# A change to a kernel

A Trainium2 kernel in raw Bass. Each change is traced through the code before it is run; then its result is given, and at the end why.

## The inputs

From the reference program:

~~~python
kernel_name = 'mk_adj_resnorm_d1_adj_r2_22cf1c'
_drawn_inputs = setup_inputs
def setup_inputs(seed: int=0):
    np.random.seed(seed)
    _w = jnp.asarray
    def _rec_inputs():
        import jax
        import jax.numpy as jnp
        _gk = jax.random.key(seed)
        x = -0.0005207 + 1.001 * jax.random.normal(jax.random.fold_in(_gk, 1), (8192, 128), jnp.float32)
        _w = (1.0 + jnp.arange(8192, dtype=jnp.float32)) ** (-0.5)
        _w = _w / _w.mean()
        _pij = jnp.clip(0.00195312 * _w[:, None] * _w[None, :], 0.0, 1.0)
        _a = jax.random.uniform(jax.random.fold_in(_gk, 2), (8192, 8192)) < _pij
        adj = _a.astype(jnp.int32)
        return (x, adj)
    x, adj = _rec_inputs()
    def _L0_gnn_setup():
        import jax, jax.numpy as jnp
        import numpy as np
        N = 4096
        D_IN = 128
        D_OUT = 128
        NEG_INF = -9000000000000000.0
        key = jax.random.key(seed)
        k1, k2, k3, k4 = jax.random.split(key, 4)
        node_features = jax.random.normal(k1, (N, D_IN), dtype=jnp.float32)
        adjacency_matrix = jax.random.randint(k2, (N, N), 0, 2, dtype=jnp.int32)
        W = jax.random.normal(k3, (D_OUT, D_IN), dtype=jnp.float32) / np.sqrt(D_IN)
        b_W = jnp.zeros((D_OUT,), dtype=jnp.float32)
        a_vec = jax.random.normal(k4, (2 * D_OUT,), dtype=jnp.float32) / np.sqrt(2 * D_OUT)
        b_a = jnp.zeros((1,), dtype=jnp.float32)
        return {'node_features': node_features, 'adjacency_matrix': adjacency_matrix, 'W': W, 'b_W': b_W, 'a_vec': a_vec, 'b_a': b_a}
    _L0_gnn_all = _L0_gnn_setup()
    _L0_gnn_in = {k: v for k, v in _L0_gnn_all.items() if k in ('W', 'b_W', 'a_vec', 'b_a')}
    del _L0_gnn_all
    return {'x': x, 'adj': adj, 'L0_gnn_W': _L0_gnn_in['W'], 'L0_gnn_b_W': _L0_gnn_in['b_W'], 'L0_gnn_a_vec': _L0_gnn_in['a_vec'], 'L0_gnn_b_a': _L0_gnn_in['b_a']}
def setup_inputs(seed=0):
    import zlib
    import numpy as np
    out = dict(_drawn_inputs(seed))
    spreads = {'L0_gnn_b_W': (0.0, 0.1)}
    factors = {}
    for name, (base, spread) in spreads.items():
        noise = np.random.default_rng([zlib.crc32(name.encode()), seed]).standard_normal(out[name].shape)
        drawn = base * np.exp(spread * noise) if base else spread * noise
        out[name] = jnp.asarray(drawn.astype(out[name].dtype))
    for name, factor in factors.items():
        out[name] = (out[name] * factor).astype(out[name].dtype)
    return out
~~~

## The kernel

This version passes the check below. Lines that stand in the diff are not repeated here, as marked.

~~~python
import concourse.bass as bass
from concourse import mybir
from concourse.alu_op_type import AluOpType as ALU
from contextlib import ExitStack
P = 128
F32, F16, U8, U32, I8 = (mybir.dt.float32, mybir.dt.float16, mybir.dt.uint8, mybir.dt.uint32, mybir.dt.int8)
I32, F8 = mybir.dt.int32, mybir.dt.float8e4
ACT = mybir.ActivationFunctionType
AX = mybir.AxisListType
RMAX = bass.bass_isa.ReduceOp.max
# ... lines 11 to 16 stand in the diff
NEG_SCALE = 0.5
# ... lines 18 to 24 stand in the diff
    NB = QC // P
    KT = NB * 4
    BLOCKS = N // P
    PAIRS = BLOCKS // 2
    SLAB = 2
    SLABS = 2
    SC = SLAB * QC
    SW = SC // 4
    RING = 4
    DA = D + 1
    DS = D + 2
    MV = 2 * DA
    ctx = ExitStack()
    with ctx:
        def sb(name, shape, dt):
            return ctx.enter_context(nc.sbuf_tensor(name, shape, dt))
# ... lines 41 to 59 stand in the diff
        u_row = sb("u_row", [P, 8, BLOCKS], F32)
        ident = sb("ident", [P, P], F32)
        ones = sb("ones", [P, P], F32)
# ... lines 63 to 86 stand in the diff
        acc = lambda u, m: psum[:, 2 * u + m, 0:MV]
        ps_xt = lambda g: psum[:, g % 2, :]
        ps_h = lambda g: psum[:, 2 + 2 * (g % 2):4 + 2 * (g % 2), :].rearrange("p a (b n) -> p (a b) n", b=2)
        ps_small = psum[:, 6, :]
        ps_mean = psum[:, 7, 0:D]
        adj_in = [sem(f"adj_in{r}") for r in range(RING)]
# ... lines 93 to 106 stand in the diff
        adj_rows = adj.rearrange("(r s i) (q n) -> q i r s n", s=SLAB, i=32, q=Q)
        s_tiles = s_lin.rearrange("w (q b c k) -> w q c b k", q=Q, b=NB, c=32)
        def quad(q):
            return slice(32 * q, 32 * q + 32)
        def at_least(eng, semaphore, value, first):
            if not first or value > 0:
                eng.wait_ge(semaphore, value)
        def carry(eng):
            eng.sem_inc(carried[eng.engine], 1)
        @block.sync
        def _(sp):
            def slab_in(pair, i, first):
                slab = pair * 4 + i
                if not first:
                    sp.wait_ge(edge_done, slab - RING + 1)
                for q in range(Q):
                    sp.dma_start(adj_ring[quad(q), i, :].rearrange("p (s n) -> p s n", s=SLAB),
                                 adj_rows[q, :, bass.ds(slab, 1), :, :].rearrange("i r s n -> i (r s) n")).then_inc(adj_in[i], 16)
            for q in range(Q):
# ... lines 126 to 133 stand in the diff
        @block.gpsimd
# ... lines 135 to 165 stand in the diff
            for u in range(2):
                pool.wait_ge(out_done[u], PAIRS * 16)
        @block.scalar
        def _(act):
            act.dma_start(w_sb[:], w_in).then_inc(wts_in, 16)
            act.dma_start(a_col[:], a_vec.rearrange("(c o) -> o c", c=2), allow_slow_non_contiguous=True).then_inc(wts_in, 16)
            act.dma_start(bw_col[:], b_w.rearrange("(o c) -> o c", c=1), allow_slow_non_contiguous=True).then_inc(wts_in, 16)
            act.dma_start(bias_row[0:1, 0:D], b_w.rearrange("(c o) -> c o", c=1)).then_inc(wts_in, 16)
            act.dma_start(ba_sb[:], b_a.rearrange("(c o) -> c o", c=1)).then_inc(wts_in, 16)
            for g in range(NB):
                act.wait_ge(xt_ps, g + 1)
# ... lines 177 to 183 stand in the diff
            act.wait_ge(s_out, 2 * Q * 16)
            for q in range(Q):
                act.dma_start(s2_row[quad(q), :], s_lin[1:2, q * QC:(q + 1) * QC].to_broadcast([32, QC])).then_inc(s2_row_in, 16)
            act.dma_start(s1_lin[:], s_lin[0].rearrange("(h s i) -> s h i", h=2, i=32)).then_inc(s1_lin_in, 16)
            act.dma_start(s1_blk[:], s_lin[0].rearrange("(n p) -> n p", p=P)).then_inc(s1_lin_in, 16)
# ... lines 189 to 203 stand in the diff
                slab = blk * SLABS + sl
                at_least(act, code_done, slab - 1, first)
                for s in range(SLAB):
# ... lines 207 to 212 stand in the diff
            def load_x(blk, u, first):
# ... lines 214 to 242 stand in the diff
            pe.wait_ge(wts_in, 5 * 16)
            nc.tensor.transpose(ps_small[:, 0:D], w_sb[:], ident[:]).then_inc(wt_ps, 1)
            nc.tensor.matmul(ps_mean[:, 0:2], w_sb[:], a_col[:], start=True, stop=True).then_inc(wt_ps, 1)
            nc.tensor.matmul(ps_mean[0:1, 64:66], bw_col[:], a_col[:], start=True, stop=True).then_inc(wt_ps, 1)
            pe.wait_ge(bias_sb, 1)
            pe.wait_ge(wt_sb, 3)
            nc.tensor.matmul(ps_small[:, 256:256 + DS], ones[0:1, :], bias_row[:], start=True, stop=True).then_inc(bias_ps, 1)
            pe.wait_ge(x_in, Q * 16)
            def turn_x(g):
                if g >= 2:
                    pe.wait_ge(xt_sb, g - 1)
                for k in range(4):
                    last = nc.tensor.transpose(ps_xt(g)[:, k * P:(k + 1) * P], x_all[:, g, k, :], ident[:])
                last.then_inc(xt_ps, 1)
            turn_x(0)
            for g in range(NB):
                if g + 1 < NB:
                    turn_x(g + 1)
                pe.wait_ge(xt_sb, g + 1)
                if g >= 2:
                    pe.wait_ge(h_sb, g - 1)
                for k in range(4):
                    last = nc.tensor.matmul(ps_h(g)[:, k, 0:DS], xt[:, g % 2, k * P:(k + 1) * P], wt[:], start=True, stop=True)
# ... lines 266 to 288 stand in the diff
                                                start=(t == 0), stop=(t == KT - 1))
                last.then_inc(acc_done, 1)
            for u in range(2):
                block_sums(0, u, True)
            with pe.Fori(1, PAIRS) as pair:
                for u in range(2):
                    block_sums(pair, u, False)
        @block.vector
        def _(dve):
            dve.wait_ge(wt_ps, 3)
            nc.vector.tensor_copy(wt[:, 0:D], ps_small[:, 0:D]).then_inc(wt_sb, 1)
            nc.vector.tensor_copy(wt[:, D:DS], ps_mean[:, 0:2]).then_inc(wt_sb, 1)
            nc.vector.tensor_scalar(bias_row[0:1, D:D + 1], ps_mean[0:1, 64:65], ba_sb[0:1, 0:1], None, ALU.add).then_inc(bias_sb, 1)
            nc.vector.tensor_copy(bias_row[0:1, D + 1:DS], ps_mean[0:1, 65:66]).then_inc(wt_sb, 1)
            dve.wait_ge(bias_ps, 1)
            nc.vector.tensor_copy(bias_all[:], ps_small[:, 256:256 + DS]).then_inc(bias_sb, 1)
# ... lines 305 to 321 stand in the diff
            nc.vector.tensor_reduce(tops[:, 2:3], tops[:, 4:4 + NB], AX.X, ALU.max).then_inc(vchain, 1)
            dve.wait_ge(top_red, 1)
            nc.vector.tensor_scalar(v_col[:, 0, :], s_col[:, 1, :], top_all[:, 0:1], None, ALU.subtract).then_inc(v_arg, 1)
# ... lines 325 to 426 stand in the diff
    import concourse.bacc as _bacc
    from concourse import mybir as _mybir
    from concourse.bass_utils import run_bass_kernel_spmd as _run
    nc = _bacc.Bacc("TRN2", target_bir_lowering=False, num_devices=1)
    arrays, args = {}, []
    for name in _INS:
        a = _np.ascontiguousarray(inputs[name])
        arrays[f"in_{name}"] = a
        args.append(nc.dram_tensor(f"in_{name}", a.shape, _mybir.dt.from_np(a.dtype), kind="ExternalInput").ap())
    n, d = inputs["x"].shape
    out = nc.dram_tensor("out_0", (n, d), _mybir.dt.float32, kind="ExternalOutput").ap()
    s_lin = nc.dram_tensor("s_lin", (2, n), _mybir.dt.float32, kind="Internal").ap()
    gat_kernel(nc, *args, out, s_lin)
    r = _run(nc, [arrays], core_ids=[0])
    return r.results[0]["out_0"]
~~~

## The check

Each version is built for the chip and then run in the instruction-level simulator with its race detector on. The run must end, and the outputs must be finite and agree with the reference within bounds. A version can fail by a data race, a semaphore race, a deadlock, NaN or inf, wrong values, a read of memory that it has not written, or a refusal by the build. The simulator fills memory that was never written with NaN and refuses most reads of bytes that still belong to an earlier tile.

## Change 1, to the kernel above

~~~diff
--- before.py
+++ after.py
@@ -11,6 +11,7 @@
 D = 128
 Q = 4
 SLOPE = 0.2
+HEAD = 12
 EPS = 1e-5
 EDGE = 0x78
 POS, NEG = 0x38, 0x40
@@ -18,7 +19,8 @@
 WORD = 0x01010101
 W_TOP = 2.0 ** 15
 TINY = 1e-30
-TAIL_STEPS = 7
+POOL_STEPS = 5
+TAIL_STEPS = 2
 def gat_kernel(nc, x, adj, w_in, b_w, a_vec, b_a, out, s_lin):
     N = x.shape[0]
     QC = N // Q
@@ -41,19 +43,22 @@
         def sem(name):
             return ctx.enter_context(nc.semaphore(name))
         adj_ring = sb("adj_ring", [P, RING, SC], I32)
-        work = sb("work", [P, 4 * KT * P // 4 + 2 * SW], U32)
+        mask_words = sb("mask_words", [P, KT * P], U32)
+        turned = sb("turned", [P, 2, SW], U32)
         w_parts = sb("w_parts", [P, KT, 2, MV], F16)
         s2_row = sb("s2_row", [P, QC], F32)
         edge = sb("edge", [P, 2, SC], U8)
         sign = sb("sign", [P, 2, SC], I8)
         scaled = sb("scaled", [P, 2, MV], F32)
         both = sb("both", [P, 2, MV], F32)
-        num = sb("num", [P, 2, DA], F32)
+        num = sb("num", [P, 2, D], F32)
         x_blk = sb("x_blk", [P, 2, D], F32)
         y_blk = sb("y_blk", [P, 2, D], F32)
         o_blk = sb("o_blk", [P, 2, D], F32)
         h_mean = sb("h_mean", [P, D], F32)
-        rden = sb("rden", [P, 2, 4], F32)
+        den = sb("den", [P, 2, 4], F32)
+        rest = sb("rest", [P, 2, D], F32)
+        minus_half = sb("minus_half", [P, 1], F32)
         stats = sb("stats", [P, 2, 6], F32)
         mv = sb("mv", [P, 2, 4], F32)
         s1_stripe = sb("s1_stripe", [P, N // 32], F32)
@@ -63,24 +68,22 @@
         a_col = sb("a_col", [P, 2], F32)
         bw_col = sb("bw_col", [P, 1], F32)
         ba_sb = sb("ba_sb", [1, 1], F32)
+        v_col = sb("v_col", [P, 6, KT], F32)
         tops = sb("tops", [P, 20], F32)
         top_all = sb("top_all", [P, 8], F32)
-        eps_col = sb("eps_col", [P, 1], F32)
         psum = ctx.enter_context(nc.psum_tensor("psum", [P, 8, 512], F32))
         early = sign[:, :, :].bitcast(F32).rearrange("p u n -> p (u n)")
-        sizes = [0, D, DS, DS, DS, 2 * KT, 6 * KT, N // P, N // 32, P]
+        sizes = [0, D, DS, DS, DS, 2 * KT, N // P, N // 32, P]
         starts = [sum(sizes[:n + 1]) for n in range(len(sizes))]
-        w_sb, wt, bias_row, bias_all, s_col, v_col, s1_lin, s1_rep, s1_blk = (early[:, a:b] for a, b in zip(starts, starts[1:]))
+        w_sb, wt, bias_row, bias_all, s_col, s1_lin, s1_rep, s1_blk = (early[:, a:b] for a, b in zip(starts, starts[1:]))
         bias_row, s1_blk = bias_row[0:1], s1_blk[0:BLOCKS]
         s_col = s_col.rearrange("p (w t) -> p w t", w=2)
-        v_col = v_col.rearrange("p (w t) -> p w t", w=6)
         s1_lin = s1_lin.rearrange("p (h i) -> p h i", h=2)
         s1_rep = s1_rep.rearrange("p (h q i) -> p h q i", h=2, q=Q)
-        masks = work[:, 0:4 * KT * P // 4].rearrange("p (u m b s i) -> p u m b s i", u=2, m=2, b=NB, s=4)
-        masks8 = work[:, 0:4 * KT * P // 4].bitcast(F8).rearrange("p (u m n) -> p u m n", u=2, m=2)
-        turned = work[:, 4 * KT * P // 4:4 * KT * P // 4 + 2 * SW].rearrange("p (u w) -> p u w", u=2)
-        hs = work[:, 0:KT * DS].bitcast(F32).rearrange("p (t d) -> p t d", d=DS)
+        masks = mask_words[:, :].rearrange("p (u m b s i) -> p u m b s i", u=2, m=2, b=NB, s=4)
+        masks8 = mask_words[:, :].bitcast(F8).rearrange("p (u m n) -> p u m n", u=2, m=2)
         x_all = adj_ring[:, 2:4, :].bitcast(F32).rearrange("p u n -> p (u n)").rearrange("p (b k d) -> p b k d", b=NB, k=4)
+        hs = x_all.rearrange("p b k d -> p (b k) d")
         xt = adj_ring[:, 1, :].bitcast(F32).rearrange("p (u n) -> p u n", u=SC // 512)
         edge32 = edge[:, :, :].bitcast(U32)
         sign32 = sign[:, :, :].bitcast(U32)
@@ -93,14 +96,15 @@
         x_in, wts_in, x_blk_in, out_done = sem("x_in"), sem("wts_in"), [sem(f"x_blk_in{u}") for u in range(2)], [sem(f"out_done{u}") for u in range(2)]
         s_out, s2_row_in, s1_lin_in = sem("s_out"), sem("s2_row_in"), sem("s1_lin_in")
         consts, ident0 = sem("consts"), sem("ident0")
+        pool_step, den_done, rest_done, rden_done = sem("pool_step"), sem("den_done"), sem("rest_done"), sem("rden_done")
         wt_ps, wt_sb, bias_ps, bias_sb = sem("wt_ps"), sem("wt_sb"), sem("bias_ps"), sem("bias_sb")
-        xt_ps, xt_sb, h_ps, h_sb = sem("xt_ps"), sem("xt_sb"), sem("h_ps"), sem("h_sb")
-        vchain, top_red, aug_set, s_copied, mean_ps, mean_sb = sem("vchain"), sem("top_red"), sem("aug_set"), sem("s_copied"), sem("mean_ps"), sem("mean_sb")
-        v_arg, v_exp, v_scaled, w_hi, w_lo = sem("v_arg"), sem("v_exp"), sem("v_scaled"), sem("w_hi"), sem("w_lo")
+        xt_ps, xt_sb, h_ps, h_sb, s_sb = sem("xt_ps"), sem("xt_sb"), sem("h_ps"), sem("h_sb"), sem("s_sb")
+        vchain, top_red, aug_hi, aug_lo, mean_ps, mean_sb = sem("vchain"), sem("top_red"), sem("aug_hi"), sem("aug_lo"), sem("mean_ps"), sem("mean_sb")
+        v_arg, v_exp, v_scaled, w_hi, w_lo = sem("v_arg"), sem("v_exp"), sem("v_scaled"), [sem(f"w_hi{m}") for m in range(2)], sem("w_lo")
         s1_spread, s1_ps, s1_set, u_arg, u_exp, u_set = sem("s1_spread"), sem("s1_ps"), sem("s1_set"), sem("u_arg"), sem("u_exp"), sem("u_set")
         edge_done, sign_done, code_done, turn_done, mask_done = sem("edge_done"), sem("sign_done"), sem("code_done"), sem("turn_done"), sem("mask_done")
-        acc_done, scaled_done, both_done, num_done, y_done, std_done, norm_done = (sem(n) for n in ("acc_done", "scaled_done", "both_done", "num_done", "y_done", "std_done", "norm_done"))
-        h_top, rstd_done, tail = sem("h_top"), sem("rstd_done"), sem("tail")
+        acc_done, scaled_done, both_done, num_done, y_done, norm_done = (sem(n) for n in ("acc_done", "scaled_done", "both_done", "num_done", "y_done", "norm_done"))
+        h_top, tail = sem("h_top"), sem("tail")
         carried = {e: sem(f"carried_{n}") for n, e in (("pool", nc.gpsimd.engine), ("pe", nc.tensor.engine), ("dve", nc.vector.engine))}
         block = ctx.enter_context(nc.Block())
         x_tiles = x.rearrange("(q b c k) d -> q c b (k d)", q=Q, b=NB, c=32)
@@ -126,8 +130,11 @@
                 sp.dma_start(x_all[quad(q)].rearrange("p b k d -> p b (k d)"), x_tiles[q]).then_inc(x_in, 16)
             slab_in(0, 0, True)
             sp.wait_ge(h_sb, NB)
-            for i in range(1, 4):
-                slab_in(0, i, True)
+            slab_in(0, 1, True)
+            for i in range(2):
+                sp.wait_ge(w_lo, (i + 1) * KT)
+                sp.wait_ge(mean_ps, i + 1)
+                slab_in(0, 2 + i, True)
             with sp.Fori(1, PAIRS) as pair:
                 for i in range(4):
                     slab_in(pair, i, False)
@@ -135,31 +142,54 @@
         def _(pool):
             nc.gpsimd.memset(ident[:], 0.0).then_inc(ident0, 1)
             nc.gpsimd.memset(ones[:], 1.0).then_inc(consts, 1)
-            nc.gpsimd.memset(eps_col[:], EPS).then_inc(consts, 1)
+            nc.gpsimd.memset(minus_half[:], -0.5).then_inc(consts, 1)
             pool.wait_ge(ident0, 1)
             nc.gpsimd.affine_select(out=ident[:], in_=ident[:], compare_op=ALU.not_equal, fill=1.0, base=0,
                                     pattern=[[-1, P]], channel_multiplier=1).then_inc(consts, 1)
             pool.wait_ge(vchain, 3)
             nc.gpsimd.partition_all_reduce(top_all[:, 0:3], tops[:, 0:3], P, RMAX).then_inc(top_red, 1)
-            def sums(blk, u, first):
+            pool.wait_ge(v_scaled, 2)
+            for t in range(KT):
+                nc.gpsimd.tensor_scalar(w_parts[:, t, 1, 0:D], hs[:, t, :], v_col[:, 5, t:t + 1], 1.0,
+                                        ALU.mult, ALU.mult).then_inc(w_hi[1], 1)
+            pool.wait_ge(mean_sb, 1)
+            def sums(pair, u):
+                blk = pair * 2 + u
+                def step(ins, n):
+                    ins.then_inc(pool_step, 1)
+                    pool.wait_ge(pool_step, blk * POOL_STEPS + n)
+                    carry(pool)
                 pool.wait_ge(both_done, blk + 1)
-                nc.gpsimd.tensor_tensor(num[:, u, :], both[:, u, 0:DA], both[:, u, DA:MV], ALU.add).then_inc(num_done, 1)
-            def norm(blk, u, first):
-                pool.wait_ge(rstd_done, blk + 1)
+                step(nc.gpsimd.tensor_tensor(den[:, u, 0:1], both[:, u, D:DA], both[:, u, MV - 1:MV], ALU.add), 1)
+                nc.gpsimd.tensor_scalar(den[:, u, 1:2], den[:, u, 0:1], TINY, top_all[:, 4:5], ALU.max, ALU.mult).then_inc(den_done, 1)
+                step(nc.gpsimd.tensor_scalar(den[:, u, 2:3], den[:, u, 0:1], 0.0, None, ALU.is_equal), 2)
+                nc.gpsimd.tensor_tensor(num[:, u, :], both[:, u, 0:D], both[:, u, DA:MV - 1], ALU.add).then_inc(num_done, 1)
+                step(nc.gpsimd.tensor_scalar(rest[:, u, :], h_mean[:], den[:, u, 2:3], 1.0, ALU.mult, ALU.mult), 3)
+                pool.wait_ge(x_blk_in[u], (pair + 1) * 16)
+                nc.gpsimd.tensor_tensor(rest[:, u, :], rest[:, u, :], x_blk[:, u, :], ALU.add).then_inc(rest_done, 1)
+            def norm(pair, u):
+                blk = pair * 2 + u
+                def step(ins, n):
+                    ins.then_inc(pool_step, 1)
+                    pool.wait_ge(pool_step, blk * POOL_STEPS + n)
+                    carry(pool)
+                pool.wait_ge(y_done, blk + 2)
                 carry(pool)
+                step(nc.gpsimd.tensor_scalar(mv[:, u, 2:3], mv[:, u, 1:2], EPS, 1.0, ALU.add, ALU.mult), 4)
+                step(nc.gpsimd.tensor_tensor(mv[:, u, 3:4], mv[:, u, 2:3], minus_half[:], ALU.pow), 5)
                 nc.gpsimd.tensor_scalar(o_blk[:, u, :], y_blk[:, u, :], mv[:, u, 0:1], mv[:, u, 3:4],
                                         ALU.subtract, ALU.mult).then_inc(norm_done, 1)
-            def store(pair, u, first):
+            def store(pair, u):
                 blk = pair * 2 + u
                 pool.wait_ge(norm_done, blk + 1)
                 pool.dma_start(out[bass.ds(blk * P, P), :], o_blk[:, u, :]).then_inc(out_done[u], 16)
             def both_blocks(pair, first):
                 for u in range(2):
-                    sums(pair * 2 + u, u, first)
+                    sums(pair, u)
                     if not first:
                         pool.wait_ge(out_done[u], pair * 16)
-                    norm(pair * 2 + u, u, first)
-                    store(pair, u, first)
+                    norm(pair, u)
+                    store(pair, u)
             both_blocks(0, True)
             with pool.Fori(1, PAIRS) as pair:
                 both_blocks(pair, False)
@@ -177,7 +207,7 @@
                 if g >= 2:
                     act.wait_ge(h_ps, g - 1)
                 nc.scalar.copy(xt[:, g % 2, :], ps_xt(g)).then_inc(xt_sb, 1)
-            act.wait_ge(s_copied, 1)
+            act.wait_ge(s_sb, NB)
             for w in range(2):
                 for q in range(Q):
                     act.dma_start(s_tiles[w, q], s_col[quad(q), w, :].rearrange("p (b k) -> p b k", k=4)).then_inc(s_out, 16)
@@ -189,15 +219,11 @@
             act.wait_ge(v_arg, 1)
             nc.scalar.activation(v_col[:, 2, :], v_col[:, 0, :], ACT.Exp).then_inc(v_exp, 1)
             nc.scalar.activation(v_col[:, 3, :], v_col[:, 0, :], ACT.Exp, scale=SLOPE).then_inc(v_exp, 1)
-            act.wait_ge(aug_set, 1)
+            def high(tiles):
+                for t in tiles:
+                    nc.scalar.mul(w_parts[:, t, 0, 0:D], hs[:, t, :], v_col[:, 4, t:t + 1]).then_inc(w_hi[0], 1)
             act.wait_ge(v_scaled, 2)
-            for t in range(KT):
-                for m in range(2):
-                    nc.scalar.mul(w_parts[:, t, m, 0:DA], hs[:, t, 0:DA], v_col[:, 4 + m, t:t + 1]).then_inc(w_hi, 1)
-            act.wait_ge(mean_ps, 1)
-            nc.scalar.mul(h_mean[:], ps_mean, 1.0 / N).then_inc(mean_sb, 1)
-            act.wait_ge(u_arg, 1)
-            nc.scalar.activation(u_row[:, 4:6, :], u_row[:, 2:4, :], ACT.Exp).then_inc(u_exp, 1)
+            high(range(0, HEAD))
             act.wait_ge(s2_row_in, Q * 16)
             act.wait_ge(s1_set, 1)
             def signs(blk, u, sl, first):
@@ -207,6 +233,11 @@
                     col = slab * SLAB + s
                     nc.scalar.activation(sign[:, sl, s * QC:(s + 1) * QC], s2_row[:], ACT.Sign,
                                          bias=s1_stripe[:, bass.ds(col, 1)]).then_inc(sign_done, 1)
+            def rows_of_block():
+                act.wait_ge(mean_ps, 2)
+                nc.scalar.mul(h_mean[:], ps_mean, 1.0 / N).then_inc(mean_sb, 1)
+                act.wait_ge(u_arg, 1)
+                nc.scalar.activation(u_row[:, 4:6, :], u_row[:, 2:4, :], ACT.Exp).then_inc(u_exp, 1)
             def scale(blk, u):
                 act.wait_ge(acc_done, blk + 1)
                 nc.scalar.mul(scaled[:, u, :], acc(u, 0), u_row[:, 4, bass.ds(blk, 1)]).then_inc(scaled_done, 1)
@@ -214,29 +245,26 @@
                 if not first:
                     act.wait_ge(y_done, blk)
                 act.dma_start(x_blk[:, u, :], x[bass.ds(blk * P, P), :]).then_inc(x_blk_in[u], 16)
-            def std(blk, u):
-                act.wait_ge(y_done, blk + 2)
-                nc.scalar.activation(mv[:, u, 2:3], mv[:, u, 1:2], ACT.Sqrt, bias=eps_col[:]).then_inc(std_done, 1)
-            def iteration(pair, first):
+            def iteration(pair):
                 for u in range(2):
                     blk = pair * 2 + u
-                    signs(blk, u, 0, first)
-                    if not first:
-                        scale(blk - 2, u)
-                    if not first:
-                        load_x(blk - 1, 1 - u, False)
-                    elif u == 1:
-                        load_x(0, 0, True)
-                    signs(blk, u, 1, first)
-                    if not first:
-                        std(blk - 2, u)
-            iteration(0, True)
+                    signs(blk, u, 0, False)
+                    signs(blk, u, 1, False)
+                    scale(blk - 2, u)
+                    load_x(blk - 1, 1 - u, False)
+            for u in range(2):
+                signs(u, u, 0, True)
+                signs(u, u, 1, True)
+                if u == 0:
+                    high(range(HEAD, KT))
+                    rows_of_block()
+                else:
+                    load_x(0, 0, True)
             with act.Fori(1, PAIRS) as pair:
-                iteration(pair, False)
+                iteration(pair)
             load_x(BLOCKS - 1, 1, False)
             for u in range(2):
                 scale(BLOCKS - 2 + u, u)
-                std(BLOCKS - 2 + u, u)
         @block.tensor
         def _(pe):
             pe.wait_ge(consts, 3)
@@ -266,23 +294,25 @@
                 last.then_inc(h_ps, 1)
             pe.wait_ge(h_sb, NB)
             for t in range(KT):
-                last = nc.tensor.matmul(ps_mean, ones[:], hs[:, t, 0:D], start=(t == 0), stop=(t == KT - 1))
-            last.then_inc(mean_ps, 1)
+                last = nc.tensor.matmul(ps_mean, ones[:], hs[:, t, :], start=(t == 0), stop=(t == KT - 1))
+                if t % (KT // 2) == KT // 2 - 1:
+                    last.then_inc(mean_ps, 1)
             pe.wait_ge(s1_spread, 1)
             for half in range(2):
                 last = nc.tensor.transpose(ps_small[:, half * P:(half + 1) * P],
                                            s1_rep[:, half].rearrange("s q i -> s (q i)"), ident[:])
             nc.tensor.transpose(ps_small[:, 2 * P:2 * P + BLOCKS], s1_blk[:], ident[0:BLOCKS, 0:BLOCKS]).then_inc(s1_ps, 1)
-            pe.wait_ge(w_lo, 2 * KT)
-            pe.wait_ge(u_set, 1)
             def block_sums(pair, u, first):
                 blk = pair * 2 + u
                 if not first:
                     pe.wait_ge(both_done, blk - 1)
                 pe.wait_ge(mask_done, 2 * SLABS * (blk + 1))
-                carry(pe)
+                if not first:
+                    carry(pe)
                 for t in range(KT):
                     b, k = divmod(t, 4)
+                    if first and u == 0:
+                        pe.wait_ge(w_lo, 2 * t + 2)
                     for m in range(2):
                         o = b * 4 * P + k
                         last = nc.tensor.matmul(acc(u, m), masks8[:, u, m, o:o + 4 * (P - 1) + 1:4], w_parts[:, t, m, :],
@@ -305,17 +335,18 @@
             dve.wait_ge(bias_sb, 2)
             for g in range(NB):
                 dve.wait_ge(h_ps, g + 1)
-                nc.vector.tensor_tensor(hs[:, 4 * g:4 * g + 4, :], ps_h(g)[:, :, 0:DS],
-                                        bias_all[:].rearrange("p (a d) -> p a d", a=1).to_broadcast([P, 4, DS]), ALU.add).then_inc(h_sb, 1)
+                nc.vector.tensor_tensor(s_col[:, :, 4 * g:4 * g + 4].rearrange("p w t -> p t w"), ps_h(g)[:, :, D:DS],
+                                        bias_all[:, D:DS].rearrange("p (a d) -> p a d", a=1).to_broadcast([P, 4, 2]), ALU.add).then_inc(s_sb, 1)
+                nc.vector.tensor_tensor(hs[:, 4 * g:4 * g + 4, :], ps_h(g)[:, :, 0:D],
+                                        bias_all[:, 0:D].rearrange("p (a d) -> p a d", a=1).to_broadcast([P, 4, D]), ALU.add).then_inc(h_sb, 1)
                 if g >= 1:
                     dve.wait_ge(h_sb, g)
-                    nc.vector.tensor_reduce(tops[:, 4 + g - 1:4 + g], hs[:, 4 * g - 4:4 * g, 0:D], AX.XY, ALU.max,
+                    nc.vector.tensor_reduce(tops[:, 4 + g - 1:4 + g], hs[:, 4 * g - 4:4 * g, :], AX.XY, ALU.max,
                                             apply_absolute_value=True).then_inc(h_top, 1)
             dve.wait_ge(h_sb, NB)
-            nc.vector.tensor_copy(s_col[:].rearrange("p w t -> p t w"), hs[:, :, D:DS]).then_inc(s_copied, 1)
-            nc.vector.tensor_reduce(tops[:, 4 + NB - 1:4 + NB], hs[:, KT - 4:KT, 0:D], AX.XY, ALU.max,
+            nc.vector.tensor_reduce(tops[:, 4 + NB - 1:4 + NB], hs[:, KT - 4:KT, :], AX.XY, ALU.max,
                                     apply_absolute_value=True).then_inc(h_top, 1)
-            dve.wait_ge(s_copied, 1)
+            dve.wait_ge(s_sb, NB)
             nc.vector.tensor_reduce(tops[:, 0:1], s_col[:, 1, :], AX.X, ALU.max).then_inc(vchain, 1)
             nc.vector.tensor_reduce(tops[:, 1:2], s_col[:, 1, :], AX.X, ALU.min, negate=True).then_inc(vchain, 1)
             dve.wait_ge(h_top, NB)
@@ -325,102 +356,113 @@
             nc.vector.tensor_scalar(top_all[:, 3:4], top_all[:, 2:3], TINY, None, ALU.max).then_inc(vchain, 1)
             dve.wait_ge(vchain, 4)
             nc.vector.reciprocal(top_all[:, 4:5], top_all[:, 3:4]).then_inc(vchain, 1)
-            nc.vector.tensor_copy(hs[:, :, D], top_all[:, 3:4].to_broadcast([P, KT])).then_inc(aug_set, 1)
             dve.wait_ge(vchain, 5)
             dve.wait_ge(v_exp, 2)
             for m in range(2):
                 nc.vector.tensor_scalar(v_col[:, 4 + m, :], v_col[:, 2 + m, :], top_all[:, 4:5], W_TOP, ALU.mult, ALU.mult).then_inc(v_scaled, 1)
+            for m in range(2):
+                nc.vector.tensor_scalar(w_parts[:, :, m, D], v_col[:, 2 + m, :], W_TOP, None, ALU.mult).then_inc(aug_hi, 1)
+            dve.wait_ge(aug_hi, 2)
+            for m in range(2):
+                nc.vector.scalar_tensor_tensor(w_parts[:, :, m, MV - 1], v_col[:, 2 + m, :], W_TOP, w_parts[:, :, m, D],
+                                               ALU.mult, ALU.subtract).then_inc(aug_lo, 1)
             dve.wait_ge(s1_lin_in, 32)
             nc.vector.tensor_copy(s1_rep[:], s1_lin[:].rearrange("p h (a i) -> p h a i", a=1).to_broadcast([P, 2, Q, 32])).then_inc(s1_spread, 1)
             dve.wait_ge(v_scaled, 2)
-            dve.wait_ge(aug_set, 1)
-            for t in range(KT):
-                for m in range(2):
-                    dve.wait_ge(w_hi, 2 * t + m + 1)
-                    nc.vector.scalar_tensor_tensor(w_parts[:, t, m, DA:MV], hs[:, t, 0:DA], v_col[:, 4 + m, t:t + 1],
-                                                   w_parts[:, t, m, 0:DA], ALU.mult, ALU.subtract).then_inc(w_lo, 1)
-            dve.wait_ge(s1_ps, 1)
-            nc.vector.tensor_copy(s1_stripe[:], ps_small[:, 0:2 * P]).then_inc(s1_set, 1)
-            nc.vector.tensor_scalar(u_row[:, 0, :], ps_small[:, 2 * P:2 * P + BLOCKS], top_all[:, 0:1], None, ALU.add).then_inc(vchain, 1)
-            dve.wait_ge(vchain, 6)
-            nc.vector.scalar_tensor_tensor(u_row[:, 1, :], u_row[:, 0, :], SLOPE, u_row[:, 0, :], ALU.mult, ALU.max).then_inc(vchain, 1)
-            dve.wait_ge(vchain, 7)
-            nc.vector.tensor_tensor(u_row[:, 2, :], u_row[:, 0, :], u_row[:, 1, :], ALU.subtract).then_inc(vchain, 1)
-            nc.vector.scalar_tensor_tensor(u_row[:, 3, :], u_row[:, 0, :], SLOPE, u_row[:, 1, :], ALU.mult, ALU.subtract).then_inc(vchain, 1)
-            dve.wait_ge(vchain, 9)
-            nc.vector.engine_nop().then_inc(u_arg, 1)
-            nc.vector.engine_nop().then_inc(y_done, 1)
-            dve.wait_ge(u_exp, 1)
-            nc.vector.tensor_scalar(u_row[:, 6, :], u_row[:, 5, :], NEG_SCALE, None, ALU.mult).then_inc(u_set, 1)
-            dve.wait_ge(u_set, 1)
-            dve.wait_ge(mean_sb, 1)
-            dve.wait_ge(w_lo, 2 * KT)
-            def slab_codes(pair, u, sl, first):
-                blk = pair * 2 + u
-                slab = blk * SLABS + sl
+            def low(tiles):
+                for t in tiles:
+                    for m in range(2):
+                        dve.wait_ge(w_hi[m], t + 1)
+                        nc.vector.scalar_tensor_tensor(w_parts[:, t, m, DA:MV - 1], hs[:, t, :], v_col[:, 4 + m, t:t + 1],
+                                                       w_parts[:, t, m, 0:D], ALU.mult, ALU.subtract).then_inc(w_lo, 1)
+            def row_factors():
+                nc.vector.tensor_scalar(u_row[:, 0, :], ps_small[:, 2 * P:2 * P + BLOCKS], top_all[:, 0:1], None, ALU.add).then_inc(vchain, 1)
+                dve.wait_ge(vchain, 6)
+                nc.vector.scalar_tensor_tensor(u_row[:, 1, :], u_row[:, 0, :], SLOPE, u_row[:, 0, :], ALU.mult, ALU.max).then_inc(vchain, 1)
+                dve.wait_ge(vchain, 7)
+                nc.vector.tensor_tensor(u_row[:, 2, :], u_row[:, 0, :], u_row[:, 1, :], ALU.subtract).then_inc(vchain, 1)
+                nc.vector.scalar_tensor_tensor(u_row[:, 3, :], u_row[:, 0, :], SLOPE, u_row[:, 1, :], ALU.mult, ALU.subtract).then_inc(vchain, 1)
+                dve.wait_ge(vchain, 9)
+                nc.vector.engine_nop().then_inc(u_arg, 1)
+            def edges(pair, u, sl):
                 slot = u * SLABS + sl
                 dve.wait_ge(adj_in[slot], (pair + 1) * Q * 16)
                 nc.vector.tensor_scalar(edge[:, sl, :], adj_ring[:, slot, :], 0.0, float(EDGE), ALU.is_gt, ALU.mult).then_inc(edge_done, 1)
+            def codes(pair, u, sl):
+                slab = (pair * 2 + u) * SLABS + sl
                 dve.wait_ge(sign_done, SLAB * (slab + 1))
                 dve.wait_ge(edge_done, slab + 1)
                 nc.vector.scalar_tensor_tensor(edge32[:, sl, :], sign32[:, sl, :], POS * WORD, edge32[:, sl, :],
                                                ALU.bitwise_xor, ALU.bitwise_and).then_inc(code_done, 1)
+            def turns(pair, u, sl):
+                slab = (pair * 2 + u) * SLABS + sl
                 dve.wait_ge(code_done, slab + 1)
                 nc.vector.transpose(turned[:, sl, :], edge32[:, sl, :]).then_inc(turn_done, 1)
-            def slab_masks(pair, u, sl, first):
-                blk = pair * 2 + u
-                slab = blk * SLABS + sl
-                dve.wait_ge(turn_done, slab + 1)
-                if not first:
-                    dve.wait_ge(acc_done, blk - 1)
+            def split(pair, u, sl, m):
+                slab = (pair * 2 + u) * SLABS + sl
+                if m == 0:
+                    dve.wait_ge(turn_done, slab + 1)
                 src = turned[:, sl, :].rearrange("p (s b i) -> p b s i", s=SLAB, b=NB)
-                for m, byte in enumerate((POS, NEG)):
-                    last = nc.vector.tensor_scalar(masks[:, u, m, :, sl * SLAB:(sl + 1) * SLAB, :], src, byte * WORD, None, ALU.bitwise_and)
-                    last.then_inc(mask_done, 1)
+                nc.vector.tensor_scalar(masks[:, u, m, :, sl * SLAB:(sl + 1) * SLAB, :], src, (POS, NEG)[m] * WORD, None,
+                                        ALU.bitwise_and).then_inc(mask_done, 1)
             def combine(blk, u):
                 dve.wait_ge(scaled_done, blk + 1)
                 nc.vector.scalar_tensor_tensor(both[:, u, :], acc(u, 1), u_row[:, 6, bass.ds(blk, 1)], scaled[:, u, :],
                                                ALU.mult, ALU.add).then_inc(both_done, 1)
-            def finish(pair, u):
-                blk = pair * 2 + u
-                n = [0]
-                def step(ins):
-                    n[0] += 1
-                    ins.then_inc(tail, 1)
-                    dve.wait_ge(tail, blk * TAIL_STEPS + n[0])
+            def over_den(blk, u):
+                dve.wait_ge(den_done, blk + 1)
+                nc.vector.reciprocal(den[:, u, 3:4], den[:, u, 1:2]).then_inc(rden_done, 1)
+            def add_up(blk, u):
                 dve.wait_ge(num_done, blk + 1)
-                step(nc.vector.tensor_scalar(rden[:, u, 0:1], num[:, u, D:DA], TINY, None, ALU.max))
-                step(nc.vector.tensor_scalar(rden[:, u, 1:2], num[:, u, D:DA], 0.0, None, ALU.is_equal))
-                step(nc.vector.reciprocal(rden[:, u, 2:3], rden[:, u, 0:1]))
-                step(nc.vector.tensor_scalar(rden[:, u, 3:4], rden[:, u, 2:3], top_all[:, 3:4], None, ALU.mult))
-                dve.wait_ge(x_blk_in[u], (pair + 1) * 16)
-                step(nc.vector.scalar_tensor_tensor(y_blk[:, u, :], h_mean[:], rden[:, u, 1:2], x_blk[:, u, :], ALU.mult, ALU.add))
-                step(nc.vector.scalar_tensor_tensor(y_blk[:, u, :], num[:, u, 0:D], rden[:, u, 3:4], y_blk[:, u, :], ALU.mult, ALU.add))
-                step(nc.vector.bn_stats(stats[:, u, :], y_blk[:, u, :]))
+                dve.wait_ge(rest_done, blk + 1)
+                dve.wait_ge(rden_done, blk + 1)
+                nc.vector.scalar_tensor_tensor(y_blk[:, u, :], num[:, u, :], den[:, u, 3:4], rest[:, u, :], ALU.mult, ALU.add).then_inc(tail, 1)
+            def moments(blk, u):
+                dve.wait_ge(tail, blk * TAIL_STEPS + 1)
+                nc.vector.bn_stats(stats[:, u, :], y_blk[:, u, :]).then_inc(tail, 1)
+                dve.wait_ge(tail, blk * TAIL_STEPS + 2)
                 carry(dve)
                 nc.vector.bn_aggr(mv[:, u, 0:2], stats[:, u, :]).then_inc(y_done, 1)
-            def inverse_std(blk, u):
-                dve.wait_ge(std_done, blk + 1)
-                nc.vector.reciprocal(mv[:, u, 3:4], mv[:, u, 2:3]).then_inc(rstd_done, 1)
-            def iteration(pair, first):
+            def block_codes(pair, u):
+                for stage in (edges, codes, turns):
+                    for sl in range(SLABS):
+                        stage(pair, u, sl)
+            dve.wait_ge(s1_ps, 1)
+            nc.vector.tensor_copy(s1_stripe[:], ps_small[:, 0:2 * P]).then_inc(s1_set, 1)
+            row_factors()
+            low(range(0, HEAD))
+            block_codes(0, 0)
+            for sl in range(SLABS):
+                for m in range(2):
+                    split(0, 0, sl, m)
+            low(range(HEAD, KT))
+            dve.wait_ge(u_exp, 1)
+            nc.vector.tensor_scalar(u_row[:, 6, :], u_row[:, 5, :], NEG_SCALE, None, ALU.mult).then_inc(u_set, 1)
+            nc.vector.engine_nop().then_inc(y_done, 1)
+            dve.wait_ge(u_set, 1)
+            dve.wait_ge(mean_sb, 1)
+            block_codes(0, 1)
+            for sl in range(SLABS):
+                for m in range(2):
+                    split(0, 1, sl, m)
+            with dve.Fori(1, PAIRS) as pair:
                 for u in range(2):
-                    slab_codes(pair, u, 0, first)
-                    slab_masks(pair, u, 0, first)
-                    if not first:
-                        combine(pair * 2 + u - 2, u)
-                    slab_codes(pair, u, 1, first)
-                    if not first:
-                        finish(pair - 1, u)
-                    slab_masks(pair, u, 1, first)
-                    if not first:
-                        inverse_std(pair * 2 + u - 2, u)
-            iteration(0, True)
-            with dve.Fori(1, PAIRS) as pair:
-                iteration(pair, False)
+                    before = pair * 2 + u - 2
+                    block_codes(pair, u)
+                    combine(before, u)
+                    split(pair, u, 0, 0)
+                    split(pair, u, 0, 1)
+                    split(pair, u, 1, 0)
+                    over_den(before, u)
+                    split(pair, u, 1, 1)
+                    add_up(before, u)
+                    moments(before, u)
             for u in range(2):
-                combine(BLOCKS - 2 + u, u)
-                finish(PAIRS - 1, u)
-                inverse_std(BLOCKS - 2 + u, u)
+                before = BLOCKS - 2 + u
+                combine(before, u)
+                over_den(before, u)
+                add_up(before, u)
+                moments(before, u)
 _INS = ["x", "adj", "L0_gnn_W", "L0_gnn_b_W", "L0_gnn_a_vec", "L0_gnn_b_a"]
 def kernel(**inputs):
     import numpy as _np
~~~

### Trace

1. Hunks in order.
   - Constants: HEAD=12, POOL_STEPS=5, TAIL_STEPS=2.
   - Buffers: `work` splits into `mask_words` and `turned`; `num` shrinks; `rden` becomes `den`; `rest`, `minus_half` and a standalone `v_col` appear; `eps_col` goes. `hs` moves from `work` onto `x_all` (adj_ring slots 2 and 3).
   - Semaphores: pool_step, den_done, rest_done, rden_done, s_sb, aug_hi, aug_lo enter and `w_hi` becomes two; s_copied, aug_set, std_done, rstd_done leave.
   - SP: slabs 2 and 3 gain waits.
   - Pool: makes the m=1 high parts, the denominator, `rest` and the inverse deviation.
   - ACT: high parts split around the first signs; Sqrt goes.
   - PE: `mean_ps` in halves, `w_lo` per tile.
   - DVE: reordered, with the tail shortened.

2. Sizes: QC=2048, NB=16, KT=64, BLOCKS=64, PAIRS=32, SC=4096, SW=1024, MV=258. Does SBUF fit?
   - Large: adj_ring 65536, mask_words 32768, turned 8192, w_parts 66048, s2_row, edge and sign 24576. Sum 197120.
   - Small: scaled and both 4128; num, x_blk, y_blk, o_blk 4096; h_mean 512; den 32; rest 1024; minus_half 4; stats 48; mv 32; s1_stripe 1024; u_row 2048; ident and ones 1024; a_col, bw_col, ba_sb 16; v_col 1536; tops 80; top_all 32. Sum 15636.
   - Total 212756 against 212992 (224 KiB less the 16 KiB scratch that the Trainium skill's SBUF page gives). It fits by 236 bytes. Rounding each tensor up to 32 bytes would add 172 and still fit. The builder's real padding and any constants of its own are not printed, so this stays a residual risk.

3. Does the `early` overlay fit? Sizes sum to 128+130+130+130+128+64+256+128 = 964 words, 3856 bytes, inside sign slot 0. `signs(0,0,0)` overwrites it, so every early reader must be done. ACT waits `s1_set`; DVE issues that after `s1_ps`, the PE's last reads of `s1_rep` and `s1_blk`. The s_col DMAs are covered by `act.wait_ge(s_out, 2 * Q * 16)`, and its DVE reads by `v_arg`. `v_col`, needed by `high(range(HEAD, KT))` after the signs, is now outside. Clean.

4. `hs` over `x_all`: can DVE write group g before PE has transposed it? The write follows `dve.wait_ge(h_ps, g + 1)`, and that matmul follows the transposes of g through `xt_sb`. While `turn_x(g+1)` runs, DVE writes only group g. The s_col add reads the same ps_h(g) just before the h_sb add; PE reuses those banks after `h_sb >= g-1`, and VectorE is FIFO with a drain between operations, so the earlier read is over.

5. Slab 2 overwrites hs tiles 0..31, slab 3 tiles 32..63. `sp.wait_ge(w_lo, (i + 1) * KT)` asks 64, then 128: two increments per tile give exactly tiles 0..31, then all. Each low part waited `w_hi[m] >= t+1`, so the ACT and Pool reads are over. The mean matmuls are covered by `mean_ps` 1 and 2 (t=31, t=63), and the maxima by `h_top` NB, which DVE awaited. Slot 1 (xt) is loaded only after `h_sb` NB.

6. Startup cycle? ACT: high 0..11, signs of block 0, high 12..63, rows_of_block, signs of block 1. DVE: low 0..11, block_codes(0,0), splits, low 12..63, wait `u_exp`.
   - DVE's codes need slabs 0 and 1 (no dependence on w_lo) and ACT's signs, whose guards for slabs 0 and 1 are -1 and 0 and so skipped.
   - ACT's signs need `s1_set`, issued before `low`.
   - `rows_of_block` needs `u_arg` from `row_factors()`, also earlier.
   - Block 1 codes need slabs 2 and 3, hence w_lo 128, already issued. No cycle.

7. w_parts columns: 0:128 high h, 128 high v, 129:257 low h, 257 low v. `both[:, u, D:DA]` with `MV - 1:MV`, and `0:D` with `DA:MV - 1`, match. v is at most 1 after the maximum is subtracted, so v·32768 fits fp16. `aug_lo` is awaited by nobody; PE reads column 257 after `w_lo`, whose increments come from later DVE operations in the FIFO, so the write is earlier. The `aug_hi` read-back does wait.

8. The split lost its `acc_done` wait. Could masks be overwritten under PE? At block b, `combine(before, u)` precedes the splits; it waits `scaled_done >= b-1`, which ACT issues after `acc_done >= b-1`, the end of block b-2 in the same u. Closed by that chain.

9. PE also lost `u_set`, which had ordered ACT's own write and read of `u_row[:, 4]`. Scale(0) comes after `signs(2, ...)`, whose first guard is `code_done >= 3`: slab 2's codes, which DVE issues after `dve.wait_ge(u_exp, 1)`. The read-back is ordered. `h_mean` goes to Pool through `mean_sb`.

10. Steady state, b=2: ACT signs(2), scale(0) (acc_done 1), load_x(1) (y_done 1, the nop). DVE codes(2), combine(0), then den from Pool, reciprocal, add_up(0). Pool's rest needs `x_blk_in[0] >= 16`, issued before the loop. At b=63, load_x(62) waits y_done 62, meaning block 60 finished in iteration 62. Then load_x(63) waits 63, block 61, finished in iteration 63. The epilogue scales and combines 62 and 63. No cycle.

11. Pool counts: steps 1,2,3 in sums and 4,5 in norm make five per block, matching POOL_STEPS. Each Pool read-back (den 0, den 2, rest, mv 2, mv 3) follows a wait. `tail`: add_up 1, bn_stats 2, matching TAIL_STEPS.

12. Reuse two blocks later: `num`, `den`, `rest` are rewritten after `both_done`, issued after moments(b-2) had waited add_up's tail. `both` is rewritten after add_up waited num_done, rest_done and rden_done. `mv` and `y_blk` are rewritten after num_done(b), which Pool issues after waiting norm_done of b-2. x_blk is reloaded after y_done, which follows rest_done. All ordered.

13. Values: den·(1/top) inverted gives top/den; an empty row gives a finite reciprocal times zero plus h_mean. (var+EPS)^-0.5 replaces Sqrt and reciprocal. Pool touches only SBUF. `minus_half` is ordered through `consts` 3, PE, DVE and `v_scaled`. Whether Pool takes `ALU.pow` the Trainium skill does not say.

14. Weighing: no race, cycle or wrong count was found. The riskiest new access is slabs 2 and 3 landing on live hs tiles, closed by the `w_lo` and `mean_ps` waits on SP. What remains is the 236-byte margin and the legality of `pow`, both refusals by the build. The forecast is a pass.

Verdict before the run: it passes the check (chance of passing: 77 in 100).

### Result

The version was refused by the build.

~~~text
AssertionError: ran out of SBUF while allocating tensor tops (dt.float32[128, 20]); need 80B, have 32B (base=229312, top=229344)
  line 481, in kernel: gat_kernel(nc, *args, out, s_lin)
  line 72, in gat_kernel: tops = sb("tops", [P, 20], F32)
  line 42, in sb: return ctx.enter_context(nc.sbuf_tensor(name, shape, dt))
~~~

## Trying a fix

The allocator reports 32 bytes free (229344 less 229312) where `tops` asks for 80. Step 2 counted 212644 bytes before `tops`; less the 16384 of scratch, the base stands at 212928, so padding and the builder's own reservations likely account for 284 more, and the top is another 32 short of 229376. The standalone `v_col` of 1536 bytes, moved out of the `early` overlay, sets the refusal off together with `rest`. `top_all` still needs 32 bytes behind `tops`, so with `tops` rounded to 96 a repair must free at least 96. Row 7 of `u_row` has no reader or writer: uses are rows 0 to 3, `4:6`, 5 and 6. Dropping it frees 256 bytes without aliasing live data.

~~~diff
--- before.py
+++ after.py
@@ -63,5 +63,5 @@
         mv = sb("mv", [P, 2, 4], F32)
         s1_stripe = sb("s1_stripe", [P, N // 32], F32)
-        u_row = sb("u_row", [P, 8, BLOCKS], F32)
+        u_row = sb("u_row", [P, 7, BLOCKS], F32)
         ident = sb("ident", [P, P], F32)
         ones = sb("ones", [P, P], F32)
~~~

With 256 bytes freed, 288 stand free at `tops`; `tops` and `top_all` take at most 128 after rounding, leaving 160, and only the PSUM tensor follows. The highest row used is 6, so seven rows suffice, and no lifetime or wait changes. The refusal may have hidden a second fault: Pool's `ALU.pow` may not build, and the long semaphore chains have not yet run. The traced orders and counts hold, which favours a pass. Chance of passing: 77 in 100.

The patched version passed the check.

The run confirms that 256 freed bytes suffice and that Pool's `ALU.pow` builds; the patched version was not run on a chip. The patch cures the shortage and gives up nothing, since row 7 of `u_row` is unused. Row 1 of `v_col` is unused too, but dropping it would mean renumbering. "The traced orders and counts hold" is false of step 3: the `early` sizes sum to 1094 words, not 964.

## Why change 1 failed

The rule is the one of the Trainium skill's SBUF page: 224 KiB per partition less the descriptor scratch leaves about 208 KiB, and the allocator's padding and reservations come out of that too. Before the change `v_col` shared bytes with `sign` through `early`, and there was no `rest`. The change adds 2552 raw bytes, from 210204 to 212756, and that growth used up the room.

On a chip. The build refuses this version, so no program exists and nothing reaches a chip.

The trace in hindsight. Step 2 went wrong. Its raw sum of 212756 and its rounding of 172 are right, but it set them against exactly 212992, saying "It fits by 236 bytes". The SBUF page says only "≈208 KiB usable", so that limit was assumed exact. With rounding the margin was only 64 bytes, and the message implies about 160 bytes fewer available, if each tensor is rounded up to 32. The printed shapes already showed a margin too thin to forecast a fit. Step 14 named the risk, yet ranked a pass above it.

Step 3 also added wrongly. The overlay's sizes sum to 1094 words, 4376 bytes, not 964 and 3856. `s1_blk` therefore crosses from `sign` slot 0 (4096 bytes) into slot 1. This is harmless, because the writes to both slots follow `s1_set`.

Step 4 is off by one group where it says "While `turn_x(g+1)` runs, DVE writes only group g". PE issues `turn_x(g + 1)` before the matmuls of group g, and DVE writes group g only after `h_ps` reaches g + 1, so at that time it writes group g-1 at most. The overlay is safe either way.

The other refusal feared, `ALU.pow` on Pool, stands in the patched version, which passed, so it was not a fault for this check.

To carry over. When a change adds or enlarges SBUF tensors, or moves them out of an overlay, and the SBUF sum comes within a few hundred bytes of the approximate 208 KiB, round every tensor up and treat the limit as inexact: a margin smaller than the unknown reserves should count towards a refusal.
